# A change to a kernel

A Trainium2 kernel in raw Bass. Each change is traced through the code before it is run; then its result is given, and at the end why.

## The inputs

The reference program's inputs, by name, type and shape:

~~~text
x: float32 [8, 128, 256]
ctx_1024: float32 [8, 128, 128]
fside_BxSx2_0: float32 [8, 128, 2]
mask_BxS2_bf1: bool [8, 128]
g_xattn: float32 [4]
g_ffn: float32 [4]
L0_xattn_Wq: float32 [256, 2048]
L0_xattn_Wk: float32 [128, 2048]
L0_xattn_Wv: float32 [128, 2048]
L0_xattn_Wo: float32 [2048, 256]
L0_xattn_gq: float32 [128]
L0_xattn_gk: float32 [128]
L0_ffn_gate_W_packed: int32 [2048, 128]
L0_ffn_gate_scales: float32 [2048, 8]
L0_ffn_up_W_packed: int32 [2048, 128]
L0_ffn_up_scales: float32 [2048, 8]
L0_ffn_down_W_packed: int32 [256, 1024]
L0_ffn_down_scales: float32 [256, 64]
L1_xattn_Wq: float32 [256, 256]
L1_xattn_bq: float32 [256]
L1_xattn_Wk: float32 [128, 256]
L1_xattn_bk: float32 [256]
L1_xattn_Wv: float32 [128, 256]
L1_xattn_bv: float32 [256]
L1_xattn_Wkv_dca: float32 [128, 512]
L1_xattn_bkv_dca: float32 [512]
L1_xattn_qn_w: float32 [16]
L1_xattn_qn_b: float32 [16]
L1_xattn_kn_w: float32 [16]
L1_xattn_kn_b: float32 [16]
L1_xattn_kn_dca_w: float32 [16]
L1_xattn_kn_dca_b: float32 [16]
L1_xattn_Wo: float32 [256, 256]
L1_xattn_bo: float32 [256]
L1_ffn_input2: float32 [256, 256]
L1_ffn_scale: float32 []
L1_ffn_scale1: float32 []
L2_xattn_Wq: float32 [256, 2048]
L2_xattn_Wk: float32 [128, 1024]
L2_xattn_Wv: float32 [128, 1024]
L2_xattn_Wo: float32 [2048, 256]
L2_ffn_wq_gate: int32 [704, 256]
L2_ffn_s_gate: float32 [704]
L2_ffn_wq_up: int32 [704, 256]
L2_ffn_s_up: float32 [704]
L2_ffn_wq_down: int32 [256, 704]
L2_ffn_s_down: float32 [256]
L3_xattn_Wq: float32 [256, 256]
L3_xattn_Wkv: float32 [128, 512]
L3_xattn_Wout: float32 [256, 256]
L3_xattn_bout: float32 [256]
L3_ffn_gate_w: float32 [16, 256]
L3_ffn_w1: float32 [16, 256, 176]
L3_ffn_w2: float32 [16, 176, 256]
L3_ffn_sw1: float32 [1, 256, 176]
L3_ffn_sw2: float32 [1, 176, 256]
~~~

## The kernel

This version passes the check below. Parts that the changes do not touch are left out, as marked.

~~~python
from contextlib import ExitStack
import concourse.bass as bass
from concourse import mybir
F32 = mybir.dt.float32
BF16 = mybir.dt.bfloat16
I32 = mybir.dt.int32
U32 = mybir.dt.uint32
U8 = mybir.dt.uint8
ALU = mybir.AluOpType
ACT = mybir.ActivationFunctionType
AX = mybir.AxisListType.X
P = 128
B = 8
CB = 4
CT = CB * P
D = 256
STAGES = 16
WIDE, FFN, NARROW, FP8 = "wide", "ffn", "narrow", "fp8"
KIND = [WIDE, FFN, NARROW, FP8, WIDE, FFN, NARROW, FFN]
HEADS = 16
MOE_H = 176
EXPERTS = 16
MOE_ALL = (EXPERTS + 1) * MOE_H
HID2 = 704
NEG = 1e30
RSQRT_SEED = float(0x5F3759DF)
def tile_sizes(total):
    return [min(P, total - i) for i in range(0, total, P)]
TILES = {1: tile_sizes(2048), 5: tile_sizes(HID2), 7: tile_sizes(MOE_ALL)}
FFN_BASE = {n: sum(len(TILES[m // 2]) for m in range(n) if m // 2 in TILES) for n in range(STAGES)}
DOWN_BASE = {n: FFN_BASE[n] - sum(m // 2 in TILES for m in range(n)) for n in range(STAGES)}
TURN_LAG, OUT_LAG = 4, 5
# ... lines 33 to 37 left out
        self.keys = 112 if s == 2 else 128
# ... lines 39 to 43 left out
        self.q_step = 4
# ... lines 45 to 48 left out
    def steps(self):
        for t in range(B):
            for k, (f, g) in enumerate(self.order):
                yield t, f, g, k, self.group_base + t * self.n + k
GATE_LEAD = {1: 0, 5: 0, 7: 8}
DOWN_LAG = 2
def build(nc, dram, out):
    with ExitStack() as ctx:
        def sb(name, shape, dt=F32):
            return ctx.enter_context(nc.sbuf_tensor(name, shape, dt))
        sems = {}
        def sem(name):
            sems[name] = ctx.enter_context(nc.semaphore(name))
            return sems[name]
        bank = [ctx.enter_context(nc.psum_tensor(f"bank{i}", [P, 512], F32)) for i in range(8)]
# ... lines 64 to 70 left out
        x_sb = sb("x_sb", [P, B, D])
        xn = sb("xn", [P, 2, CB, D])
# ... lines 73 to 80 left out
        scales8 = sb("scales8", [P, 4])
# ... lines 82 to 87 left out
        stats = sb("stats", [P, CB, 6])
        mv = sb("mv", [P, CB, 2])
        x_rstd = sb("x_rstd", [P, CB])
# ... lines 91 to 100 left out
        A = sb("A", [P, 10240])
        Bw = sb("Bw", [P, 12288])
        H = sb("H", [P, 8192])
        S = sb("S", [P, 5120])
        R = sb("R", [P, 4608])
        X = sb("X", [P, 1024])
        def ring(region, off, n, cols=512):
            return [region[:, off + i * cols:off + (i + 1) * cols] for i in range(n)]
        def split(ap, pattern, **kw):
            return ap.rearrange(pattern, **kw)
# ... lines 111 to 146 left out
        w8_tmp, q8_tmp = ring(H, 512, 2), ring(Bw, 10240, 2, 1024)
# ... lines 148 to 157 left out
        np_ring, npt_ring = ring(S, 2048, 6), ring(R, 3072, 2)
# ... lines 159 to 170 left out
        v_chain, tg_ready = sem("v_chain"), sem("tg_ready")
# ... lines 172 to 175 left out
        ln_done, xT_mm, xT_cp = sem("ln_done"), sem("xT_mm"), sem("xT_cp")
        y_ready, resid_done, stored = sem("y_ready"), sem("resid_done"), sem("stored")
# ... lines 178 to 190 left out
            sem("n_ptc_a"), sem("n_otm"), sem("n_otc"), sem("vpad_zero"))
# ... lines 192 to 195 left out
        NAR = {s: Narrow(s) for s in (2, 6)}
        def turn_bank(n, f):
            if n == 0 or KIND[(n - 1) // 2] in (WIDE, FP8):
                return f
            if KIND[(n - 1) // 2] == NARROW:
                return 2
            return 4 + f
        DCA_V_STEPS = [3, 4, 6, 7, 9, 10, 12, 13]
        WIDE_INDEX = {0: 0, 1: 1, 8: 2, 9: 3}
        block = ctx.enter_context(nc.Block())
        @block.sync
        def _(sp):
            def load(dst, src, what):
                sp.dma_start(dst, src).then_inc(ld[what], 16)
            load(consts[:, :], dram["consts"], "const")
            load(ctx_tok[:, :, :], dram["ctx"].rearrange("b p d -> p b d"), "ctx")
# ... lines 212 to 225 left out
            for p in range(12):
                if p >= 3:
                    sp.wait_ge(fp4_done, 2 * (p - 2))
                name, cols = ("gate", "up", "down")[p // 4], slice(512 * (p % 4), 512 * (p % 4) + 512)
                packed, scale = fp4_slot[p % 3]
                load(packed.bitcast(I32), dram[f"ff0_{name}"][:, cols], f"fp4_{p % 3}")
                load(scale,
                     dram[f"ff0_{name}_s"][:, cols].unsqueeze(1).broadcast_to([8, 16, 512]), f"fp4_{p % 3}")
            sp.wait_ge(fp4_done, 24)
            for dst, name in ((q_bias, "bq"), (kv_bias, "bkv"), (dca_bias, "bkv_dca"), (ln_w[:, 0:16], "qn_w"),
                              (ln_w[:, 16:32], "kn_w"), (ln_b[:, 0:16], "qn_b"), (ln_b[:, 16:32], "kn_b"),
                              (dca_lnw, "kn_dca_w"), (dca_lnb, "kn_dca_b"), (out_bias[2], "bo")):
                load(dst, dram[name].partition_broadcast(P), "L1rows")
            sp.wait_ge(y_ready, 4)
            load(A[:, 0:512], dram["L1_wq"], "L1")
            load(A[:, 512:1024], dram["L1_wkv"], "L1")
            load(A[:, 1024:1536], dram["L1_dca"], "L1")
            load(A[:, 1536:2048], dram["L1_wo"], "L1")
            load(H[:, 0:512], dram["w8"], "L1")
            sp.wait_ge(y_ready, 8)
            load(Bw[:, 0:4096], dram["L2_wqT"], "L2")
            load(Bw[:, 4096:5120], dram["L2_wkT"], "L2")
            load(Bw[:, 5120:6144], dram["L2_wvT"], "L2")
            load(Bw[:, 6144:10240], dram["L2_wo"], "L2")
            sp.wait_ge(resid_done, 12)
            load(down_scale, dram["s_down"].partition_broadcast(P), "late")
            load(out_bias[6], dram["bout"].partition_broadcast(P), "late")
            load(ffn2_scale[:, 0, :], dram["s_gate"], "late")
            load(ffn2_scale[:, 1, :], dram["s_up"], "late")
            sp.wait_ge(pre_mm, 24)
            load(Bw[:, 0:1408].bitcast(I32), dram["ff2_gate"], "ff2")
            load(Bw[:, 1408:2816].bitcast(I32), dram["ff2_up"], "ff2")
            load(Bw[:, 2816:4352].bitcast(I32), dram["ff2_down"], "ff2")
            load(Bw[:, 4352:4864], dram["L3_wq"], "ff2")
            load(Bw[:, 4864:5376], dram["L3_wkv"], "ff2")
            load(Bw[:, 5376:5888], dram["L3_wo"], "ff2")
            load(Bw[:, 5888:12032], dram["moe_w2"], "ff2")
            load(Bw[:, 12032:12064], dram["router"], "ff2")
            sp.wait_ge(y_ready, 20)
            load(A[:, 0:2 * MOE_ALL], dram["moe_w1"], "moe1")
            for c in range(2):
                for j in range(2):
                    sp.wait_ge(resid_done, 2 * (14 + c) + j + 1)
                    b = CB * c + 2 * j
                    sp.dma_start(out[b:b + 2].rearrange("b p d -> p b d"), x_sb[:, b:b + 2, :]).then_inc(stored, 16)
            sp.wait_ge(stored, 64)
        @block.tensor
        def _(pe):
            def transpose_x(n, f):
                c = n % 2
                pe.wait_ge(ln_done, n + 1)
                for b in range(CB):
                    src = xn[:, c, b, f::2] if n // 2 == 1 else xn[:, c, b, f * P:(f + 1) * P]
                    mm = nc.tensor.transpose(bank[turn_bank(n, f)][:, b * P:(b + 1) * P], src, ident)
                mm.then_inc(xT_mm, 1)
            def keys0(a, b):
                for g in range(4):
                    u = 4 * b + g
                    if u >= 2:
                        pe.wait_ge(k_cp, 16 * a + u - 1)
                    nc.tensor.matmul(bank[2 + u % 2][:, :], ctxT[:, CB * a + b, :], L0_wk[:, 512 * g:512 * g + 512],
                                     start=True, stop=True).then_inc(k_mm, 1)
            def weight_products(which):
                units = [("n", i) for i in range(8)] if which == 0 else [("m", i) for i in range(8)] + [("n", i) for i in range(8)]
                base = 0 if which == 0 else 8
                for u, (kind, i) in enumerate(units):
                    if base + u >= 4:
                        pe.wait_ge(pre_cp, base + u - 3)
                    dst = bank[2 + (base + u) % 4]
                    for j in range(2):
                        h = 2 * i + j
                        if kind == "n":
                            wv = L0_wvT[:, h, :] if which == 0 else L2_wvT[:, h // 2, :]
                            wo = L0_wo[:, h, :] if which == 0 else L2_wo[:, h, :]
                            mm = nc.tensor.matmul(dst[:, j * 256:(j + 1) * 256], wv, wo, start=True, stop=True)
                        else:
                            for f in range(2):
                                mm = nc.tensor.matmul(dst[:, f * 256 + j * 128:f * 256 + (j + 1) * 128],
                                                      L2_wqT[:, h, f * P:(f + 1) * P], L2_wkT[:, h // 2, :],
                                                      start=True, stop=True)
                    mm.then_inc(pre_mm, 1)
# ... lines 307 to 517 left out
            def fp8(n):
                pe.wait_ge(xT_cp, 2 * n + 2)
                pe.wait_ge(w8_ready, 1)
                pe.wait_ge(resid_done, 2 * n)
                for j in range(2):
                    for b in (2 * j, 2 * j + 1):
                        for f in range(2):
                            mm = nc.tensor.matmul(bank[6 + j][:, (b % 2) * D:(b % 2 + 1) * D],
                                                  xqT[:, f, b * P:(b + 1) * P], w8[:, f, :],
                                                  start=(f == 0), stop=(f == 1))
                    mm.then_inc(y_ready, 1)
            def narrow(n):
# ... lines 530 to 532 left out
                def project(t):
                    bt = na.batch_base + t
                    if bt:
                        pe.wait_ge(n_tok, bt)
                    if t == CB:
                        pe.wait_ge(xT_cp, 2 * n + 4)
                    for f in range(2):
                        mm = nc.tensor.matmul(bank[1][:, 0:256], xT[:, t // CB, f, (t % CB) * P:(t % CB + 1) * P],
                                              nq[s][:, f, :], start=(f == 0), stop=(f == 1))
                    mm.then_inc(n_q, 1)
                def turn(t):
                    bt = na.batch_base + t
                    pe.wait_ge(n_tok, bt + 1)
                    if bt:
                        pe.wait_ge(n_qT, bt)
                    if t == CB // 2 + 1:
                        pe.wait_ge(xT_cp, 2 * n + 4)
                    for f in range(2):
                        mm = nc.tensor.transpose(bank[2][:, f * P:(f + 1) * P], q_tok[:, f * P:(f + 1) * P], ident)
                    mm.then_inc(n_tr, 1)
                def finish(t):
                    pe.wait_ge(n_otc, na.batch_base + t + 1)
                    for f in range(2):
                        if f == 0 and t % 2 == 0:
                            pe.wait_ge(resid_done, 2 * n + max(t // 2 - 1, 0))
                        mm = nc.tensor.matmul(bank[6 + t // 2 % 2][:, (t % 2) * D:(t % 2 + 1) * D],
                                              n_out[:, f * P:(f + 1) * P], nout[s][:, f, :],
                                              start=(f == 0), stop=(f == 1))
                    if t % 2:
                        mm.then_inc(y_ready, 1)
# ... lines 563 to 565 left out
                for i in range(len(steps) + OUT_LAG + 1):
                    if i < len(steps):
# ... lines 568 to 573 left out
                        if f == "dca":
                            for ff in range(2):
                                mm = nc.tensor.matmul(dst[:, ff * P:(ff + 1) * P], nqT[bt % 2][:, ff * P:(ff + 1) * P],
                                                      kdca[:, ff, t, :, :], start=True, stop=True)
                        else:
                            pe.wait_ge(n_kbd_g if f else n_kbd_v, bt + 1)
                            w = 4 * na.keys
                            mm = nc.tensor.matmul(dst[:, 0:w], nqT[bt % 2][:, f * P:(f + 1) * P],
                                                  kbd[f][:, g * w:(g + 1) * w], start=True, stop=True)
                        mm.then_inc(n_s, 1)
                        if k == 0 and t + 1 < B:
                            project(t + 1)
                        if k == na.q_step and t + 1 < B:
                            turn(t + 1)
                    if i in na.turn_steps:
                        m, f = na.turn_steps[i]
                        if (m, f) != (1, 0):
                            pe.wait_ge(xT_cp, 2 * (n + m) + f)
                        transpose_x(n + m, f)
                    j = i - OUT_LAG - 1
                    if j >= 0 and steps[j][3] == na.n - 1:
                        finish(steps[j][0])
                    j = i - TURN_LAG
                    if 0 <= j < len(steps):
                        t, f, g, k, gi = steps[j]
                        pe.wait_ge(n_pn, gi + 1)
                        if gi:
                            pe.wait_ge(n_ptc_a if gi % 2 == 0 else n_ptc_v, (gi + 1) // 2)
                        for u in range(2 if f == "dca" else 4):
                            w = P if f == "dca" else na.keys
                            mm = nc.tensor.transpose(bank[5][0:w, u * P:(u + 1) * P],
                                                     np_ring[gi % 6][:, u * w:(u + 1) * w], ident)
                        mm.then_inc(n_ptm, 1)
                    j = i - OUT_LAG
                    if 0 <= j < len(steps):
                        t, f, g, k, gi = steps[j]
                        bt = na.batch_base + t
                        dst = bank[0]
                        pe.wait_ge(n_ptc_a if gi % 2 else n_ptc_v, gi // 2 + 1)
                        if k == 0:
                            if bt:
# ... lines 615 to 619 left out
                                                      npt_ring[gi % 2][:, ff * P:(ff + 1) * P],
                                                      start=False, stop=True, skip_group_check=True)
                        else:
                            pe.wait_ge(n_vpad, 2 * bt + f + 1)
                            for u in range(4):
                                h = 4 * g + u
                                mm = nc.tensor.matmul(dst[:, f * P:(f + 1) * P],
                                                      vpad[f][0:na.keys, h * P:(h + 1) * P],
                                                      npt_ring[gi % 2][0:na.keys, u * P:(u + 1) * P],
                                                      start=(k == 0 and u == 0), stop=(h == na.heads - 1),
                                                      skip_group_check=True)
                        mm.then_inc(n_otm, 1)
            pe.wait_ge(ld["const"], 16)
            pe.wait_ge(ld["ctx"], 16)
            for b in range(B):
                mm = nc.tensor.transpose(bank[4 + b // 4][:, (b % 4) * P:(b % 4 + 1) * P], ctx_tok[:, b, :], ident)
            mm.then_inc(ctxT_mm, 1)
            pe.wait_ge(ctxT_cp, 1)
            for n in range(STAGES):
                kind = KIND[n // 2]
                if n == 8:
                    pe.wait_ge(ld["L2"], 64)
                    weight_products(4)
                if kind == NARROW and n % 2:
                    continue
                if n in (7, 8):
                    for f in range(2):
                        transpose_x(n, f)
                {WIDE: wide, FFN: ffn, NARROW: narrow, FP8: fp8}[kind](n)
        @block.scalar
        def _(act):
            def copy_xT(n, f):
                act.wait_ge(xT_mm, 2 * n + f + 1)
                dst = xqT[:, f, :] if n // 2 == 3 else xT[:, n % 2, f, :]
                nc.scalar.activation(dst, bank[turn_bank(n, f)][:, :], ACT.Copy).then_inc(xT_cp, 1)
            def copy_products(which):
                base = 0 if which == 0 else 8
                for u in range(8 if which == 0 else 16):
                    act.wait_ge(pre_mm, base + u + 1)
                    src = bank[2 + (base + u) % 4]
                    if which == 4 and u < 8:
                        dst = L2_m[:, :, 2 * u:2 * u + 2, :]
                        src = src[:, :].rearrange("p (f h n) -> p f h n", f=2, h=2)
                    else:
                        dst = out_w[which][:, 2 * (u % 8):2 * (u % 8) + 2, :]
                        src = src[:, :].rearrange("p (h n) -> p h n", h=2)
                    nc.scalar.activation(dst, src, ACT.Copy).then_inc(pre_cp, 1)
            def keys0(a, b):
                for g in range(4):
                    u = 4 * b + g
                    act.wait_ge(k_mm, 16 * a + u + 1)
                    if u >= 2:
                        act.wait_ge(k_red, 16 * a + u - 1)
                    src = bank[2 + u % 2][:, :]
                    nc.scalar.activation(q2_ring[u % 2], src, ACT.Square).then_inc(k_sq, 1)
                    nc.scalar.activation(heads[:, 4 * g:4 * g + 4, b * P:(b + 1) * P],
                                         src.rearrange("p (h d) -> p h d", h=4), ACT.Copy).then_inc(k_cp, 1)
            def wide(n):
                a, c, s = WIDE_INDEX[n], n % 2, n // 2
# ... lines 679 to 685 left out
                if s == 0:
                    act.wait_ge(gqk_set, 1)
                    act.wait_ge(k_red, 16 * a + 16)
                for i in range(HEADS + 3):
                    if i < HEADS:
                        act.wait_ge(q_mm, base + i + 1)
                        if i >= 2:
                            act.wait_ge(s_mm, base + i - 1)
                        nc.scalar.activation(q_ring[i % 2], bank[0][:, :], ACT.Copy).then_inc(q_cp, 1)
                        if s == 0:
                            nc.scalar.activation(q2_ring[i % 2], bank[0][:, :], ACT.Square).then_inc(q_sq, 1)
                            act.wait_ge(kT_mm, base + i + 1)
                            nc.scalar.activation(heads[:, i, :], bank[1][:, :], ACT.Copy, scale=gqk[:, 2:3])\
                                .then_inc(kT_cp, 1)
                    h = i - 3
                    if 0 <= h < HEADS:
                        act.wait_ge(pt_mm, base + h + 1)
                        if h >= 2:
                            act.wait_ge(ot_mm, base + h - 1)
                        nc.scalar.activation(pt_ring[h % 2], bank[4][:, :], ACT.Copy).then_inc(pt_cp, 1)
                    h = i - 1
                    if 0 <= h < HEADS:
                        act.wait_ge(nb, base + h + 1)
                        if h >= 4:
                            act.wait_ge(pt_mm, base + h - 3)
                        for b in range(CB):
                            cols = slice(b * P, (b + 1) * P)
# ... lines 713 to 723 left out
            def ffn(n):
                s, c = n // 2, n % 2
                base, tiles = FFN_BASE[n], TILES[s]
                if s == 7:
                    act.wait_ge(r_mm, n - 13)
                    nc.scalar.activation(score[:, :, :], bank[2][:, 0:64].rearrange("p (b e) -> p b e", b=CB),
                                         ACT.Sigmoid).then_inc(r_sig, 1)
                elif s == 5:
                    act.wait_ge(ld["late"], 64)
                ring_ = act_ring[s]
                for i in range(len(tiles) + 1):
                    if s in (1, 5):
                        first, every = (2, 3) if s == 1 else (0, 1)
                        j = (i - first) // every
                        if (i - first) % every == 0 and 1 <= j <= CB:
                            bt = NAR[s + 1].batch_base + CB * c + j
                            act.wait_ge(c_tr, bt)
                            nc.scalar.activation(kT_all[:, CB * c + j - 1, :, :],
                                                 bank[5][:, 0:256].rearrange("p (f k) -> p f k", f=2), ACT.Copy)\
# ... lines 743 to 745 left out
                    w = tiles[i]
                    act.wait_ge(g_mm, base + i + 1)
                    if i >= len(ring_):
                        act.wait_ge(h_done, base + i - len(ring_) + 1)
                    dst = ring_[i % len(ring_)][0:w, :]
                    if s == 1:
# ... lines 752 to 759 left out
                    for f in range(2):
                        copy_xT(n + 1, f)
            def narrow(n):
                s = n // 2
                na = NAR[s]
                def copy_qT(t):
                    bt = na.batch_base + t
                    act.wait_ge(n_tr, bt + 1)
                    nc.scalar.activation(nqT[bt % 2], bank[2][:, 0:256], ACT.Copy).then_inc(n_qT, 1)
                steps = list(na.steps())
                copy_qT(0)
                for i in range(len(steps) + OUT_LAG):
                    if i < len(steps):
                        t, f, g, k, gi = steps[i]
                        act.wait_ge(n_nb, gi + 1)
                        if gi >= 6:
                            act.wait_ge(n_ptm, gi - 5)
                        if f == "dca":
                            nc.scalar.activation(np_ring[gi % 6][:, 0:256], dca_diff, ACT.Exp,
                                                 scale=na.scale).then_inc(n_ex, 1)
                        else:
                            for u in range(4):
                                cols = slice(u * na.keys, (u + 1) * na.keys)
                                e = nc.scalar.activation(np_ring[gi % 6][:, cols], bank[3 + gi % 2][:, cols], ACT.Exp,
                                                         bias=n_max[:, gi % 6, u:u + 1], scale=na.scale,
                                                         accum_out=n_sum[:, gi % 6, u:u + 1])
                            e.then_inc(n_ex, 1)
                        if k == na.q_step and t + 1 < B:
                            copy_qT(t + 1)
                    if i in na.turn_steps:
                        m, f = na.turn_steps[i]
                        copy_xT(n + m, f)
                    j = i - TURN_LAG
                    if 0 <= j < len(steps) and steps[j][4] % 2:
                        t, f, g, k, gi = steps[j]
                        act.wait_ge(n_ptm, gi + 1)
                        if gi >= 2:
                            act.wait_ge(n_otm, gi - 1)
                        w, m = (P, 256) if f == "dca" else (na.keys, 512)
                        nc.scalar.activation(npt_ring[gi % 2][0:w, 0:m], bank[5][0:w, 0:m], ACT.Copy)\
                            .then_inc(n_ptc_a, 1)
                    j = i - OUT_LAG
                    if 0 <= j < len(steps) and steps[j][3] == na.n - 1:
                        t, f, g, k, gi = steps[j]
                        act.wait_ge(n_otm, gi + 1)
                        nc.scalar.activation(n_out, bank[0][:, 0:256], ACT.Copy).then_inc(n_otc, 1)
            act.wait_ge(ld["rows"], 128)
            nc.scalar.activation(tg[:, :], gates[:, :], ACT.Tanh).then_inc(tg_ready, 1)
            act.wait_ge(trig_arg, 1)
            nc.scalar.activation(trig[:, 4:6, :], trig[:, 2:4, :], ACT.Sin).then_inc(trig_sin, 1)
            act.wait_ge(ctxT_mm, 1)
            for i in range(2):
                m = nc.scalar.activation(ctxT[:, 4 * i:4 * i + 4, :].rearrange("p b k -> p (b k)"), bank[4 + i][:, :],
                                         ACT.Copy)
            m.then_inc(ctxT_cp, 1)
            for n in range(STAGES):
                kind = KIND[n // 2]
                if n == 8:
                    copy_products(4)
                if n in (7, 8):
                    for f in range(2):
                        copy_xT(n, f)
                if kind == NARROW and n % 2 == 0:
                    narrow(n)
                elif kind in (WIDE, FFN):
                    {WIDE: wide, FFN: ffn}[kind](n)
        @block.gpsimd
        def _(pool):
            def broadcast(ap, shape):
                return ap.unsqueeze(2).broadcast_to(shape)
            def selection():
                rows = sel.rearrange("p (e j) -> p e j", e=EXPERTS + 1)
                nc.gpsimd.memset(sel, 0.0).then_inc(sel_chain, 1)
                for k in range(3):
                    pool.wait_ge(sel_chain, k + 1)
                    nc.gpsimd.affine_select(out=rows, in_=rows, compare_op=ALU.not_equal, fill=1.0,
                                            base=-(EXPERTS + 1) * k, pattern=[[-1, EXPERTS + 1], [0, MOE_H]],
                                            channel_multiplier=1).then_inc(sel_chain, 1)
# ... lines 838 to 852 left out
            def narrow(n):
                s = n // 2
                na = NAR[s]
                def pad_v(t, f):
                    bt = na.batch_base + t
                    if t == 0:
                        pool.wait_ge(c_v, na.batch_base + B)
                    else:
                        pool.wait_ge(n_otm, na.group_base + (t - 1) * na.n + (f + 1) * na.groups)
                    dst = bass.AP(vpad[f].tensor, vpad[f].offset,
                                  [list(vpad[f].ap[0]), [P + na.hd, na.heads], [1, na.hd]])
                    nc.gpsimd.tensor_copy(
                        dst, v_all[:, t, f * P:(f + 1) * P].rearrange("p (h d) -> p h d", d=na.hd))\
                        .then_inc(n_vpad, 1)
                def spread_k(t):
                    if t == 0:
                        pool.wait_ge(c_kT, na.batch_base + B)
                    else:
                        pool.wait_ge(n_s, na.group_base + (t - 1) * na.n + 2 * na.groups)
                    shape = [P, na.heads, na.keys]
                    nc.gpsimd.tensor_tensor(
                        kbd[1][:, 0:na.heads * na.keys].rearrange("p (h k) -> p h k", h=na.heads),
                        kT_all[:, t, 1, 0:na.keys].unsqueeze(1).broadcast_to(shape),
                        head_mask[s].unsqueeze(2).broadcast_to(shape), ALU.mult).then_inc(n_kbd_g, 1)
                steps = list(na.steps())
                pool.wait_ge(vpad_zero, 1 if s == 2 else 2)
# ... lines 879 to 894 left out
            for n in range(STAGES):
# ... lines 896 to 904 left out
                if n == 10:
                    pool.wait_ge(resid_done, 12)
                    selection()
                if KIND[n // 2] == WIDE:
# ... lines 909 to 912 left out
        def _(dve):
            count = [0]
            def link(ins):
                count[0] += 1
                ins.then_inc(v_chain, 1)
                dve.wait_ge(v_chain, count[0])
            def mark(ins):
                count[0] += 1
                ins.then_inc(v_chain, 1)
                return count[0]
            def tt(o, a, b, op):
                return nc.vector.tensor_tensor(o, a, b, op)
            def ts(o, a, s1, s2, op0, op1=ALU.bypass):
                return nc.vector.tensor_scalar(o, a, s1, s2, op0, op1) if s2 is not None else \
                    nc.vector.tensor_scalar(o, a, s1, None, op0)
            def stt(o, a, s, b, op0, op1):
                return nc.vector.scalar_tensor_tensor(o, a, s, b, op0, op1)
            def rsqrt(dst, v, scale, eps, width, ss_index=0):
                x, y, t = (newton[:, k, 0:width] for k in range(3))
                if ss_index:
                    ts(x, v, scale, eps, ALU.mult, ALU.add).then_inc(ss_read, 1)
                    dve.wait_ge(ss_read, ss_index)
                else:
                    link(ts(x, v, scale, eps, ALU.mult, ALU.add))
                link(ts(t.bitcast(I32), x.bitcast(I32), 1, None, ALU.logical_shift_right))
                link(ts(y.bitcast(I32), t.bitcast(I32), -1.0, RSQRT_SEED, ALU.mult, ALU.add))
                for k in range(3):
                    link(tt(t, y, y, ALU.mult))
                    link(stt(t, t, -0.5, x, ALU.mult, ALU.mult))
                    if k < 2:
                        link(stt(y, t, 1.5, y, ALU.add, ALU.mult))
                return stt(dst, t, 1.5, y, ALU.add, ALU.mult)
            def quantise(v, t, u, scale):
                link(ts(v, v, scale, None, ALU.mult))
                link(ts(t.bitcast(U32), v.bitcast(U32), 0x7F800000, None, ALU.bitwise_and))
                link(ts(t, t, 2.0 ** -6, 1.5 * 2.0 ** 20, ALU.max, ALU.mult))
                link(tt(u, v, t, ALU.add))
                link(tt(v, u, t, ALU.subtract))
                link(ts(t, v, 1.1 * 2.0 ** 119, None, ALU.mult))
                return stt(v, t, 0.0, v, ALU.mult, ALU.add)
            def moments(n):
                c = n % 2
                for b in range(CB):
                    m = mark(nc.vector.bn_stats(stats[:, b, :], x_sb[:, CB * c + b, :]))
                dve.wait_ge(v_chain, m)
                for b in range(CB):
                    m = mark(nc.vector.bn_aggr(mv[:, b, :], stats[:, b, :]))
                dve.wait_ge(v_chain, m)
                link(rsqrt(x_rstd[:, :], mv[:, :, 1], 1.0, 1e-5, CB))
            def normalise(n):
                c = n % 2
                if n >= 2:
                    dve.wait_ge(xT_mm, 2 * n - 2)
                for b in range(CB):
                    m = mark(ts(xn[:, c, b, :], x_sb[:, CB * c + b, :], mv[:, b, 0:1], x_rstd[:, b:b + 1],
                                ALU.subtract, ALU.mult))
                dve.wait_ge(v_chain, m)
                if n // 2 == 3:
                    flat = xn[:, c, :, :].rearrange("p b d -> p (b d)")
                    quantise(flat, q8_tmp[0], q8_tmp[1], scales8[:, 0:1]).then_inc(ln_done, 1)
                    dve.wait_ge(ln_done, n + 1)
                else:
                    nc.vector.nop().then_inc(ln_done, 1)
            def layer_norm(n):
                moments(n)
                normalise(n)
            def residual(n, j):
                s, c = n // 2, n % 2
                dve.wait_ge(y_ready, 2 * n + j + 1)
                x = x_sb[:, CB * c + 2 * j:CB * c + 2 * j + 2, :]
                y = bank[6 + j][:, :].rearrange("p (b d) -> p b d", b=2)
                gate = tg[:, s // 2 + 4 * (s % 2):s // 2 + 4 * (s % 2) + 1]
                if s == 3:
                    gate = scales8[:, 2:3]
                if s == 5:
                    if j:
                        dve.wait_ge(resid_done, 2 * n + 1)
                    t = X[:, 0:512].rearrange("p (b d) -> p b d", b=2)
                    link(tt(t, y, down_scale.unsqueeze(1).broadcast_to([P, 2, D]), ALU.mult))
                    i = stt(x, t, gate, x, ALU.mult, ALU.add)
                elif s in (2, 6):
                    t = X[:, 768:1024]
                    link(ts(t, out_bias[s], gate, None, ALU.mult))
                    link(tt(x, x, t.unsqueeze(1).broadcast_to([P, 2, D]), ALU.add))
                    i = stt(x, y, gate, x, ALU.mult, ALU.add)
                else:
                    i = stt(x, y, gate, x, ALU.mult, ALU.add)
                i.then_inc(resid_done, 1)
            def rsqrt_and_unpack(dst, v, scale, eps, width, ss_index, p, high):
                x, y, t = (newton[:, k, 0:width] for k in range(3))
# ... lines 1003 to 1033 left out
            def keys0(a, b):
                for g in range(4):
                    u = 4 * b + g
                    dve.wait_ge(k_sq, 16 * a + u + 1)
                    nc.vector.tensor_reduce(k_ss[:, 4 * g:4 * g + 4, b],
                                            q2_ring[u % 2].rearrange("p (h d) -> p h d", h=4), AX, ALU.add)\
                        .then_inc(k_red, 1)
            def scale_keys0(a):
                dve.wait_ge(k_red, 16 * a + 16)
                flat = k_ss[:, :, :].rearrange("p h b -> p (h b)")
                rsqrt(flat, flat, 1.0 / P, 1e-5, 64).then_inc(k_rstd, 1)
                dve.wait_ge(k_rstd, a + 1)
                dve.wait_ge(k_cp, 16 * a + 16)
                for h in range(0, HEADS, 2):
                    v = heads[:, h, :].rearrange("p (b d) -> p b d", b=CB)
                    tt(v, v, k_ss[:, h, :].unsqueeze(2).broadcast_to([P, CB, P]), ALU.mult)\
                        .then_inc(k_scaled_v, 1)
# ... lines 1051 to 1108 left out
            def cast_ff2():
                dve.wait_ge(ld["ff2"], 128)
                for k, (lo, hi) in enumerate(((0, 1408), (1408, 2816), (2816, 4352))):
                    v = Bw[:, lo:hi]
                    ts(v, v.bitcast(I32), -128.0, None, ALU.add).then_inc(ff2_cast, 1)
# ... lines 1114 to 1127 left out
                def in_top2(dst, v, tie, size, ra, rb):
                    shape = [P, CB, size, size]
                    other, own = v.unsqueeze(2).broadcast_to(shape), v.unsqueeze(3).broadcast_to(shape)
                    link(tt(ra, other, own, ALU.is_equal))
                    link(tt(ra, ra, tie.unsqueeze(1).broadcast_to(shape), ALU.mult))
                    link(tt(rb, other, own, ALU.is_gt))
                    link(tt(ra, ra, rb, ALU.add))
                    link(nc.vector.tensor_reduce(dst, ra, AX, ALU.add))
                    link(ts(dst, dst, 2.0, None, ALU.is_lt))
# ... lines 1137 to 1201 left out
            def quantise_w8():
                flat = w8_raw.rearrange("p k n -> p (k n)")
                dve.wait_ge(ld["L1"], 80)
                link(quantise(flat, w8_tmp[0], w8_tmp[1], scales8[:, 1:2]))
                nc.vector.tensor_copy(w8[:, :, :], w8_raw).then_inc(w8_ready, 1)
# ... lines 1207 to 1225 left out
            def rope(dst, tmp, src, b):
                pairs = src.rearrange("p (h q e) -> p h q e", q=4, e=2)
                out_ = tmp.rearrange("p (h q e) -> p h q e", q=4, e=2)
                link(tt(dst.rearrange("p (h q) -> p h q", q=8), src.rearrange("p (h q) -> p h q", q=8),
                        cosx[:, b, :, :].rearrange("p q e -> p (q e)").unsqueeze(1).broadcast_to([P, 32, 8]),
                        ALU.mult))
                for e in range(2):
                    link(tt(out_[:, :, :, e], pairs[:, :, :, 1 - e],
                            sinx[:, b, :, e].unsqueeze(1).broadcast_to([P, 32, 4]), ALU.mult))
                return tt(dst, dst, tmp, ALU.add)
            def rope_k(c, j):
                t = CB * c + j
                dve.wait_ge(c_kv, B + t + 1)
                dve.wait_ge(c_tr, B + t)
                i = rope(k_tok, k_tmp, bank[4][:, 0:256], t)
                i.then_inc(c_tok, 1)
                nc.vector.tensor_copy(v_all[:, t, :], bank[4][:, 256:512]).then_inc(c_v, 1)
                dve.wait_ge(c_tok, B + t + 1)
            def subtract_mean(v, mean, m):
                width = v.shape[-1]
                link(nc.vector.tensor_reduce(mean, v, AX, ALU.add))
                link(ts(mean, mean, -1.0 / width, None, ALU.mult))
                link(tt(v, v, mean.unsqueeze(2).broadcast_to([P, m, width]), ALU.add))
            def square_sum(v, t, total):
                link(tt(t, v, v, ALU.mult))
                link(nc.vector.tensor_reduce(total, t, AX, ALU.add))
            def weigh(v, rstd, w, b, shape):
                link(tt(v, v, rstd.unsqueeze(2).broadcast_to(shape), ALU.mult))
                link(tt(v, v, w.broadcast_to(shape), ALU.mult))
                return tt(v, v, b.broadcast_to(shape), ALU.add)
            def centre(v, t, m):
                mean = newton_wide[:, 0, 0:m]
                subtract_mean(v, mean, m)
                square_sum(v, t, mean)
            def rescale(v, m, eps, w, b, shape):
                mean, rstd = newton_wide[:, 0, 0:m], newton_wide[:, 1, 0:m]
                link(rsqrt(rstd, mean, 1.0 / v.shape[-1], eps, m))
                return weigh(v, rstd, w, b, shape)
            def dca_k_norm():
                dve.wait_ge(dca_mm, B + 1)
                link(tt(dca_tok, bank[5][:, 0:256], dca_bias[:, 0:256], ALU.add))
                v = dca_tok.rearrange("p (h d) -> p h d", d=16)
                centre(v, dca_tmp.rearrange("p (h d) -> p h d", d=16), 16)
                link(rescale(v, 16, 1e-6, dca_lnw.unsqueeze(1), dca_lnb.unsqueeze(1), [P, 16, 16]))
                nc.vector.nop().then_inc(dca_norm, 1)
            def dca_k_spread():
                dve.wait_ge(dca_tr, 1)
                for f in range(2):
                    src = bank[5][:, f * P:(f + 1) * P].rearrange("p (b k) -> p b k", b=B)
                    shape = [P, B, 8, 16]
                    tt(kdca[:, f, :, :, :], src.unsqueeze(2).broadcast_to(shape),
                       head_mask[2].unsqueeze(1).unsqueeze(3).broadcast_to(shape), ALU.mult).then_inc(dca_ready, 1)
            def dca_v(b):
                dve.wait_ge(dca_mm, b + 1)
                link(tt(vdca[:, b, :], bank[5][:, 0:256], dca_bias[:, 256:512], ALU.add))
                v = vdca[:, b, :].rearrange("p (f k) -> p f k", f=2)
                tt(v, v, dca_mask.unsqueeze(1).broadcast_to([P, 2, P]), ALU.mult).then_inc(dca_ready, 1)
            def narrow(n):
# ... lines 1284 to 1307 left out
                def spread_k(t):
                    if t == 0:
                        dve.wait_ge(c_kT, na.batch_base + B)
                    else:
                        dve.wait_ge(n_s, na.group_base + (t - 1) * na.n + na.groups)
                    shape = [P, na.heads, na.keys]
                    tt(kbd[0][:, 0:na.heads * na.keys].rearrange("p (h k) -> p h k", h=na.heads),
                       kT_all[:, t, 0, 0:na.keys].unsqueeze(1).broadcast_to(shape),
                       head_mask[s].unsqueeze(2).broadcast_to(shape), ALU.mult).then_inc(n_kbd_v, 1)
                steps = list(na.steps())
                if s == 2:
# ... lines 1319 to 1322 left out
                for i in range(len(steps) + OUT_LAG + 2):
# ... lines 1324 to 1336 left out
                    if 0 <= j < len(steps):
                        t, f, g, k, gi = steps[j]
                        dve.wait_ge(n_ex, gi + 1)
                        m = 16 if f == "dca" else 4
                        total = n_sum[:, gi % 6, 0:m]
                        if f == "dca":
                            link(nc.vector.tensor_reduce(
                                total, np_ring[gi % 6][:, 0:256].rearrange("p (h k) -> p h k", h=16), AX, ALU.add))
                        nc.vector.reciprocal(total, total).then_inc(n_rs, 1)
                    if i > OUT_LAG and i - OUT_LAG - 1 < len(steps) and steps[i - OUT_LAG - 1][3] == na.n - 1 and steps[i - OUT_LAG - 1][0] % 2:
                        t = steps[i - OUT_LAG - 1][0]
                        residual(n + t // CB, t // 2 % 2)
                        if t % CB == CB - 1:
                            dve.wait_ge(resid_done, 2 * n + 2 + 2 * (t // CB))
                            layer_norm(n + 2 + t // CB)
                    if i == na.n - 1:
                        layer_norm(n + 1)
                    j = i - TURN_LAG
                    if 0 <= j < len(steps) and steps[j][4] % 2 == 0:
                        t, f, g, k, gi = steps[j]
                        dve.wait_ge(n_ptm, gi + 1)
                        if gi >= 2:
                            dve.wait_ge(n_otm, gi - 1)
                        w, m = (P, 256) if f == "dca" else (na.keys, 512)
                        nc.vector.tensor_copy(npt_ring[gi % 2][0:w, 0:m], bank[5][0:w, 0:m]).then_inc(n_ptc_v, 1)
                    if i < len(steps):
                        t, f, g, k, gi = steps[i]
                        if t + 1 < B:
                            if k <= 3:
# ... lines 1366 to 1371 left out
            layer_norm(0)
            dve.wait_ge(ld["rows"], 128)
            ts(gqk[:, 2:3], gqk[:, 0:1], gqk[:, 1:2], float(P) ** -0.5, ALU.mult, ALU.mult).then_inc(gqk_set, 1)
            ang, turns, args = trig[:, 0, :], trig[:, 1, :], trig[:, 2:4, :]
# ... lines 1376 to 1425 left out
def constants(np):
    c = np.zeros((128, 552), np.float32)
    p = np.arange(128)
    c[:, 0:128] = np.eye(128)
    c[:, 128:144] = p[:, None] // 8 == np.arange(16)
    c[:, 144:152] = p[:, None] // 16 == np.arange(8)
    c[:, 152:280] = p[:, None] // 16 == p[None, :] // 16
    for off, size in ((280, 16), (536, 4)):
        e = np.arange(size)
        c[:, off:off + size * size] = (e[None, :] < e[:, None]).reshape(1, -1)
    return c
def kernel(**inputs):
# ... lines 1438 to 1442 left out
    def by_rows(w, p=128):
        return w.reshape(-1, p, w.shape[-1]).transpose(1, 0, 2).reshape(p, -1)
    def by_pairs(w):
        return np.concatenate([w[:, 0::2], w[:, 1::2]], 1)
    def pad_rows(w, rows):
        return np.concatenate([w, np.zeros((rows - w.shape[0],) + w.shape[1:], w.dtype)], 0)
    def by_heads(w, heads):
        return w.reshape(w.shape[0], heads, -1).transpose(2, 1, 0).reshape(w.shape[1] // heads, -1)
# ... lines 1451 to 1482 left out
    for name, a in host.items():
        a = np.ascontiguousarray(a)
        arrays["in_" + name] = a
        dram[name] = nc.dram_tensor("in_" + name, a.shape, _mybir.dt.from_np(a.dtype), kind="ExternalInput").ap()
    out = nc.dram_tensor("out_x", (8, 128, 256), _mybir.dt.float32, kind="ExternalOutput").ap()
# ... lines 1488 to 1491 left out
~~~

## The check

Each version is built for the chip and then run in the instruction-level simulator with its race detector on. The run must end, and the outputs must be finite and agree with the reference within bounds. A version can fail by a data race, a semaphore race, a deadlock, NaN or inf, wrong values, a read of memory that it has not written, or a refusal by the build. The simulator fills memory that was never written with NaN and refuses most reads of bytes that still belong to an earlier tile.

## Change 1, to the kernel above

~~~diff
--- before.py
+++ after.py
@@ -637,7 +637,7 @@
             pe.wait_ge(ctxT_cp, 1)
             for n in range(STAGES):
                 kind = KIND[n // 2]
-                if n == 8:
+                if n == 7:
                     pe.wait_ge(ld["L2"], 64)
                     weight_products(4)
                 if kind == NARROW and n % 2:
@@ -769,6 +769,15 @@
                 steps = list(na.steps())
                 copy_qT(0)
                 for i in range(len(steps) + OUT_LAG):
+                    j = i - TURN_LAG
+                    if 0 <= j < len(steps) and steps[j][4] % 2:
+                        t, f, g, k, gi = steps[j]
+                        act.wait_ge(n_ptm, gi + 1)
+                        if gi >= 2:
+                            act.wait_ge(n_otm, gi - 1)
+                        w, m = (P, 256) if f == "dca" else (na.keys, 512)
+                        nc.scalar.activation(npt_ring[gi % 2][0:w, 0:m], bank[5][0:w, 0:m], ACT.Copy)\
+                            .then_inc(n_ptc_a, 1)
                     if i < len(steps):
                         t, f, g, k, gi = steps[i]
                         act.wait_ge(n_nb, gi + 1)
@@ -789,15 +798,6 @@
                     if i in na.turn_steps:
                         m, f = na.turn_steps[i]
                         copy_xT(n + m, f)
-                    j = i - TURN_LAG
-                    if 0 <= j < len(steps) and steps[j][4] % 2:
-                        t, f, g, k, gi = steps[j]
-                        act.wait_ge(n_ptm, gi + 1)
-                        if gi >= 2:
-                            act.wait_ge(n_otm, gi - 1)
-                        w, m = (P, 256) if f == "dca" else (na.keys, 512)
-                        nc.scalar.activation(npt_ring[gi % 2][0:w, 0:m], bank[5][0:w, 0:m], ACT.Copy)\
-                            .then_inc(n_ptc_a, 1)
                     j = i - OUT_LAG
                     if 0 <= j < len(steps) and steps[j][3] == na.n - 1:
                         t, f, g, k, gi = steps[j]
@@ -814,7 +814,7 @@
             m.then_inc(ctxT_cp, 1)
             for n in range(STAGES):
                 kind = KIND[n // 2]
-                if n == 8:
+                if n == 7:
                     copy_products(4)
                 if n in (7, 8):
                     for f in range(2):
@@ -950,28 +950,31 @@
                 link(tt(v, u, t, ALU.subtract))
                 link(ts(t, v, 1.1 * 2.0 ** 119, None, ALU.mult))
                 return stt(v, t, 0.0, v, ALU.mult, ALU.add)
-            def moments(n):
-                c = n % 2
-                for b in range(CB):
-                    m = mark(nc.vector.bn_stats(stats[:, b, :], x_sb[:, CB * c + b, :]))
+            def moments(n, batches=range(CB)):
+                lo, hi = batches[0], batches[-1] + 1
+                for b in batches:
+                    m = mark(nc.vector.bn_stats(stats[:, b, :], x_sb[:, CB * (n % 2) + b, :]))
                 dve.wait_ge(v_chain, m)
-                for b in range(CB):
+                for b in batches:
                     m = mark(nc.vector.bn_aggr(mv[:, b, :], stats[:, b, :]))
                 dve.wait_ge(v_chain, m)
-                link(rsqrt(x_rstd[:, :], mv[:, :, 1], 1.0, 1e-5, CB))
-            def normalise(n):
+                link(rsqrt(x_rstd[:, lo:hi], mv[:, lo:hi, 1], 1.0, 1e-5, hi - lo))
+            def centre_rows(n, batches=range(CB)):
                 c = n % 2
                 if n >= 2:
                     dve.wait_ge(xT_mm, 2 * n - 2)
-                for b in range(CB):
+                for b in batches:
                     m = mark(ts(xn[:, c, b, :], x_sb[:, CB * c + b, :], mv[:, b, 0:1], x_rstd[:, b:b + 1],
                                 ALU.subtract, ALU.mult))
                 dve.wait_ge(v_chain, m)
-                if n // 2 == 3:
-                    flat = xn[:, c, :, :].rearrange("p b d -> p (b d)")
-                    quantise(flat, q8_tmp[0], q8_tmp[1], scales8[:, 0:1]).then_inc(ln_done, 1)
-                    dve.wait_ge(ln_done, n + 1)
-                else:
+            def normalise(n):
+                centre_rows(n)
+                nc.vector.nop().then_inc(ln_done, 1)
+            def quantise_rows(n, batches):
+                rows = xn[:, n % 2, batches[0]:batches[-1] + 1, :].rearrange("p b d -> p (b d)")
+                w = rows.shape[-1]
+                link(quantise(rows, q8_tmp[0][:, 0:w], q8_tmp[1][:, 0:w], scales8[:, 0:1]))
+                if batches[-1] == CB - 1:
                     nc.vector.nop().then_inc(ln_done, 1)
             def layer_norm(n):
                 moments(n)
@@ -1346,11 +1349,18 @@
                     if i > OUT_LAG and i - OUT_LAG - 1 < len(steps) and steps[i - OUT_LAG - 1][3] == na.n - 1 and steps[i - OUT_LAG - 1][0] % 2:
                         t = steps[i - OUT_LAG - 1][0]
                         residual(n + t // CB, t // 2 % 2)
-                        if t % CB == CB - 1:
-                            dve.wait_ge(resid_done, 2 * n + 2 + 2 * (t // CB))
-                            layer_norm(n + 2 + t // CB)
-                    if i == na.n - 1:
-                        layer_norm(n + 1)
+                        dve.wait_ge(resid_done, 2 * n + 1 + t // 2)
+                        pair = range(t % CB - 1, t % CB + 1)
+                        moments(n + 2 + t // CB, pair)
+                        centre_rows(n + 2 + t // CB, pair)
+                        if s == 2:
+                            quantise_rows(n + 2 + t // CB, pair)
+                        elif t % CB == CB - 1:
+                            nc.vector.nop().then_inc(ln_done, 1)
+                    if i == 2:
+                        moments(n + 1)
+                    if i == 4:
+                        normalise(n + 1)
                     j = i - TURN_LAG
                     if 0 <= j < len(steps) and steps[j][4] % 2 == 0:
                         t, f, g, k, gi = steps[j]
~~~

### Trace

1. Hunks in order.
 - PE: `weight_products(4)` moves from `n == 8` to `n == 7` (banks 2..5, `pre_mm`, `pre_cp`, L2 weights in Bw).
 - ACT `narrow`: the odd-step copy of bank 5 into `npt_ring` moves to the top of the iteration (`n_ptm`, `n_otm`, `n_ptc_a`).
 - ACT: `copy_products(4)` moves to `n == 7`.
 - DVE: `moments` and the new `centre_rows` take batch ranges; `quantise_rows` quantises w = 512 columns through `q8_tmp`; `normalise` no longer quantises.
 - DVE `narrow`: the norm of stages n+2 and n+3 is done in pairs after each residual; the norm of n+1 moves to i = 2 and i = 4.

2. Are the banks free at the moved products? Base is 8, so u=0 uses bank 2, u=1 bank 3, u=3 bank 5. `turn_bank(6, f)` is 2, and `fp8(6)` waits `xT_cp` >= 14, so both copies out of bank 2 are done. Bank 5 copies are awaited before each output step by `pe.wait_ge(n_ptc_a if gi % 2 else n_ptc_v, gi // 2 + 1)`. Scores in banks 3 and 4 are consumed before `n_pn`, which PE awaited before each transpose. Stage 7 turns go to banks 0 and 1, the residuals use 6 and 7. No bank conflict appears.

3. Do PE and ACT still pair up? PE runs fp8(6), products, transposes of 7, fp8(7). ACT has nothing at n = 5 and 6, then does `copy_products(4)` and `copy_xT(7)`. Unit u=0 waits `pre_cp` 5, already reached by the first eight copies; u=4 waits 9, which is the first new copy. The last, u=15, waits 20. No cycle arises. `ld["L2"]` reaches 64 from four loads gated by `y_ready` 8, long past.

4. Can the ACT reorder deadlock? At i=5 (gi odd case j=1) ACT waits `n_ptm` 2 before its exponent of step 5. PE issues that transpose in its iteration 5 after scores 5, and it needs `n_pn` 2, from exponent 1. `n_otm` is asked for gi-1, the output of step gi-2, issued by PE in iteration i-1. A `finish` in iteration i uses j = i-6, while ACT's `n_otc` used i-5 in the previous iteration. At a `turn_steps` iteration, `copy_xT` follows the moved copy; PE issues `transpose_x` before that `n_ptm`, and its `xT_cp` wait concerns the previous turn. In the drain iterations only the two copies are left. The wait in lines 568 to 573 is not printed. The printed ones form no cycle.

5. Pair counts in narrow(4): t=1 gives `residual(4, 0)` and wait 9; t=3 wait 10; t=5 wait 11; t=7 wait 12. Each equals the increments so far. Pairs are {0,1} and {2,3}. `centre_rows(6)` waits `xT_mm` 10 and `centre_rows(7)` waits 12, which are the transposes of stages 4 and 5, the earlier readers of the same half of `xn`. `ln_done` rises once per stage, at the second pair or by the `elif` for s=6. The rstd slice is written by `link` before use. Each `q8_tmp` entry is 1024 wide, so `[:, 0:512]` fits.

6. The early `moments(n + 1)` at i = 2 reads `x_sb` of the odd half. It needs the previous stage's residual to be complete; the caller of that residual is left out. Nothing printed makes this wrong. Stats and `mv` are not reused until t=1 finishes, well after i=4.

7. Who else relied on the place of the products? The sync queue does: `sp.wait_ge(pre_mm, 24)` gates `load(Bw[:, 5888:12032], dram["moe_w2"], "ff2")`. `q8_tmp` is `ring(Bw, 10240, 2, 1024)`: Bw columns 10240..11263 and 11264..12287. The quantiser of a pair writes 10240..10751 and 11264..11775, all inside the moe_w2 destination.

8. Before the change, was that ordered? `pre_mm` 24 came after `fp8(7)`, whose `transpose_x(7)` waits `ln_done` 8, after the quantisation of stage 7. That chain held the load back. After the change, `weight_products(4)` precedes `transpose_x(7)`, so `ln_done` 8 is no longer behind `pre_mm` 24.

9. Is there another chain? Sync waits `resid_done` 12, and `fp8(6)` also waits 12. That increment comes from `residual(5, 1)` at t=7, and then DVE runs `moments(7, pair)`, `centre_rows(7, pair)` and `quantise_rows(7, pair)` for batches 2 and 3. So 12 precedes those writes and does not cover them. The product copies on ACT wait only `pre_mm`. Hence moe_w2 may be written by DMA while DVE writes and reads `q8_tmp`. SBUF is reached by DMA and engines through separate ports, as the Trainium skill's SBUF page describes.

10. One candidate is left: `fp8(6)` waits `w8_ready` 1, and the call of `quantise_w8` is not printed. Called after narrow(4), its increment would follow the pair quantisation and close the chain; called before the last pair's quantisation it would not. Its only load wait is `ld["L1"]` 80, met much earlier, so an early call is possible. No printed line closes the chain.

11. Destinations `L2_m` and `out_w[4]` are also written earlier now, beside a live `xqT` and `w8`; their regions are left out, so no finding there.

12. Weighing: counts, banks and the moved ACT copy hold up. The one fault met on printed lines is the ff2 load against `q8_tmp` for the last pair of stage 7, since `pre_mm` 24 lost its tie to `ln_done` 8. The forecast is a data race in Bw, with doubt over the unseen call of `quantise_w8`.

Verdict before the run: it fails with a data race (chance of passing: 30 in 100).

### Result

The version failed with a data race.

~~~text
RaceCondition: Single-core race (core 0)
WRITE(Bw) without proper synchronization with prior op READ(Bw) which is DVE instruction #1543, but this WRITE is only synchronized with DVE instructions through #1518. The current op is SDMA packets on HWDGE queue of SP (qSPDynamicHW) engines 0,1,2,3,4,5,6,7,8,9,10,11,12,13,14,15 (#69 on engine 0).
Prior Instruction I-11245 : DVE TensorScalarPtr wait:S[v_chain]>=1150 out=[dt.float32@xn_set+1536:[[2048, 128], [1, 512]]] in=[dt.float32@Bw_set+10240:[[12288, 128], [1, 512]], 0, dt.float32@xn_set+1536:[[2048, 128], [1, 512]]] op0=AluOpType.mult reverse0=False op1=AluOpType.add reverse1=False apply_transpose=False is_tensor_scalar_addr=False is_scalar_tensor_tensor=True is_tensor_tensor_scan=False negate_second_output=False  update:S[v_chain]++1
Current Instruction I-135 :  SP DMACopy out=[dt.float32@Bw_set+5888:[[12288, 128], [1, 6144]]] in=[dt.float32@in_moe_w2_set:[[6144, 128], [1, 6144]]] queue=qSPDynamicHW mode=Copy oob_is_err=True cce_op=AluOpType.bypass single_packet=False ant_dge_precooked=True  update:S[ld_ff2]+=16
~~~

## Trying a fix

Steps 8 and 9 found this: DVE #1543 is the closing `stt` of `quantise`, reading `q8_tmp[0]` at Bw+10240 for xn+1536, stage 7's second pair. The `moe_w2` load covers DVE only through #1518. It needs `ln_done` 8 directly.

~~~diff
--- before.py
+++ after.py
@@ -254,4 +254,5 @@
             load(ffn2_scale[:, 1, :], dram["s_up"], "late")
             sp.wait_ge(pre_mm, 24)
+            sp.wait_ge(ln_done, 8)
             load(Bw[:, 0:1408].bitcast(I32), dram["ff2_gate"], "ff2")
             load(Bw[:, 1408:2816].bitcast(I32), dram["ff2_up"], "ff2")
~~~

The `nop` that raises `ln_done` to 8 follows the `link` on #1543, so the new wait puts every use of `q8_tmp` before the load. Narrow(4) raises it without any `ff2` data, so no cycle arises, and later increments follow on the same engine. The remaining risk is a hidden fault: `L2_m` or `out_w[4]`, now written earlier, may overlap `xqT`, `w8` or scratch in left-out lines. Chance of passing: 77 in 100.

The patched version passed the check.

The pass confirms that `ln_done` 8 closes the race and that no second fault of the version, such as the overlap feared from left-out lines, shows in the check; the patched version was not run on a chip. The patch cures the fault but gives up some overlap: the loads into Bw columns 0 to 5887 wait too, though they miss `q8_tmp`. By the printed lines the wait could stand just before the `moe_w2` load; that placement was not run.

## Why change 1 failed

A write by another engine, or by a DMA that another engine issues, needs a semaphore path from an engine's earlier read of the same bytes. In the passing kernel `transpose_x(7)`, which waits for `ln_done` 8, stood before the products on PE, so `pre_mm` 24 carried that path. A chip could be harmed too: the Trainium skill's big-picture page calls unsynchronised access to the same memory a real hazard, and the DMA could replace the scratch while it is in use (not run).

The trace in hindsight. The forecast was right. Steps 7 to 9 decided it, and they hold. The first run settles the doubt of step 10: the unprinted call of `quantise_w8` did not order the load. Step 2 on banks 3 and 4, step 4 on the unprinted waits, step 6 on the preceding residual and step 11 on the destinations rested partly on left-out lines. The failing run stopped at the race and left them open; the patched version passed with those parts of the change in place, so the check found no fault there.

To carry over. When work that raises a semaphore moves ahead of a wait on its engine, list every access gated by that semaphore, loads by DMA included, and check whether the passed wait was what ordered it after earlier uses of the same bytes.
